# A change to a kernel

A Trainium2 kernel in Tile. Each change is traced through the code before it is run; then its result is given, and at the end why.

## The inputs

From the reference program:

~~~python
kernel_name = 'mk_flamingo_gated_d1_seqx_r4_e39b7e'
~~~

The reference program's inputs, by name, type and shape:

~~~text
x: float32 [8, 512, 256]
ctx_1024: float32 [8, 1601, 256]
g_xattn: float32 [1]
g_ffn: float32 [1]
L0_xattn_Wq: float32 [256, 256]
L0_xattn_Wk: float32 [256, 256]
L0_xattn_Wv: float32 [256, 256]
L0_xattn_Wo: float32 [256, 256]
L0_ffn_router_w: float32 [8, 256]
L0_ffn_w1: float32 [8, 256, 1024]
L0_ffn_w2: float32 [8, 1024, 256]
~~~

## The kernel

This version passes the check below.

~~~python
from contextlib import ExitStack
import concourse.bass as bass
import concourse.tile as tile
from concourse import mybir
from concourse._compat import with_exitstack
F32 = mybir.dt.float32
F32R = mybir.dt.float32r
I32 = mybir.dt.int32
U32 = mybir.dt.uint32
AF = mybir.ActivationFunctionType
ALU = mybir.AluOpType
AX = mybir.AxisListType
PS = bass.MemoryType.PSUM
DR = bass.MemoryType.DRAM
N, D, L, H, DH = 512, 256, 1601, 16, 16
E, HID = 8, 1024
NLT = 13
CH = [(0, 384), (384, 384), (768, 384), (1152, 449)]
LAG = 2
AHEAD = 3
BLK = 256
EPS = 1e-5
@with_exitstack
def gated_xattn_moe(ctx: ExitStack, tc, x, ctxT, g1, g2, wqT, wkT, wvT, woT, rwT, w1, w2, cmat, crow, out):
    nc = tc.nc
    B = x.shape[0]
    T = B * N
    CAP = T
    NROW = E * CAP + BLK
    NBLK = (2 * T + E * (BLK - 1)) // BLK
    def pe(ins):
        tc.keep_in_program_order(ins)
    xnt = nc.dram_tensor("xn_table", (T + 128, D), F32).ap()
    lst = nc.dram_tensor("slot_list", (NROW, 2), I32).ap()
    const = ctx.enter_context(tc.tile_pool(name="const", bufs=1))
    ident = const.tile([128, 128], F32, name="ident")
    nc.sync.dma_start(out=ident, in_=cmat[0])
    upper = const.tile([128, 128], F32, name="upper")
    nc.sync.dma_start(out=upper, in_=cmat[1])
    ones = const.tile([128, 128], F32, name="ones")
    nc.gpsimd.memset(ones, 1.0)
    rows = const.tile([128, 3, 64], F32, name="rows")
    nc.sync.dma_start(out=rows, in_=crow)
    iota8 = rows[:, 0, 0:E]
    ebase = rows[:, 1, 0:E]
    iotab = rows[:, 2, 0:NBLK]
    pidf = rows[:, 0, 63:64]
    mhalf = const.tile([128, 4], F32, name="mhalf")
    nc.gpsimd.memset(mhalf, -0.5)
    tg = const.tile([128, 2], F32, name="tg")
    nc.sync.dma_start(out=tg[:, 0:1], in_=g1.rearrange("(a b) -> a b", a=1).to_broadcast([128, 1]))
    nc.sync.dma_start(out=tg[:, 1:2], in_=g2.rearrange("(a b) -> a b", a=1).to_broadcast([128, 1]))
    nc.scalar.activation(tg, tg, AF.Tanh)
    cum = const.tile([128, E], F32, name="cum")
    nc.gpsimd.memset(cum, 0.0)
    actx = ExitStack()
    w = actx.enter_context(tc.tile_pool(name="w", bufs=1))
    ws = {}
    for nm, src in (("q", wqT), ("k", wkT), ("v", wvT), ("o", woT)):
        t = w.tile([128, 2, D], F32, name="w" + nm)
        nc.sync.dma_start(out=t, in_=src.rearrange("(k p) f -> p k f", p=128))
        ws[nm] = t
    rw = w.tile([128, 2, E], F32, name="rw")
    nc.sync.dma_start(out=rw, in_=rwT.rearrange("(k p) e -> p k e", p=128))
    li = w.tile([128, NROW // 128, 2], I32, name="li")
    nc.gpsimd.memset(li.rearrange("p a c -> p (a c)"), 0)
    nc.vector.tensor_scalar(li[:, :, 0], li[:, :, 0], pidf, float(T), ALU.add, ALU.add)
    nc.sync.dma_start(out=lst.rearrange("(a p) c -> p a c", p=128), in_=li)
    z = w.tile([128, D], F32, name="z")
    nc.gpsimd.memset(z, 0.0)
    nc.sync.dma_start(out=xnt[T:T + 128, :], in_=z)
    nc.sync.dma_start(out=out[T:T + 128, :], in_=z)
    NQ = 4
    qzs = []
    for i in range(NQ):
        t = w.tile([128, 4, N], F32R, name=f"qz{i}")
        nc.vector.memset(t.rearrange("p a n -> p (a n)").bitcast(F32), 0.0)
        qzs.append(t)
    vxs = []
    for i in range(2):
        t = w.tile([128, NLT, H, DH + 1], F32, name=f"vx{i}")
        nc.gpsimd.memset(t[:, :, :, DH], 1.0)
        vxs.append(t)
    NV = LAG + 2
    vps = []
    for i in range(NV):
        t = w.tile([128, 4, 32], F32, name=f"vp{i}")
        nc.gpsimd.memset(t.rearrange("p a n -> p (a n)"), 0.0)
        vps.append(t)
    dpool = actx.enter_context(tc.tile_pool(name="dscr", bufs=2, space=DR))
    cpool = actx.enter_context(tc.tile_pool(name="ctx", bufs=3))
    kstp = actx.enter_context(tc.tile_pool(name="kst", bufs=3))
    ktp = actx.enter_context(tc.tile_pool(name="kt", bufs=4))
    xp = actx.enter_context(tc.tile_pool(name="xp", bufs=1))
    sm = actx.enter_context(tc.tile_pool(name="sm", bufs=4))
    ep = actx.enter_context(tc.tile_pool(name="ep", bufs=LAG + 1))
    sps = actx.enter_context(tc.tile_pool(name="sps", bufs=3, space=PS))
    avp = actx.enter_context(tc.tile_pool(name="avp", bufs=1, space=PS))
    mps = actx.enter_context(tc.tile_pool(name="mps", bufs=1, space=PS))
    KT, QZ, XT = {}, {}, {}
    def misc(name):
        t = mps.tile([128, 512], F32, name=name, tag="misc")
        return t
    def layernorm(src, dst, nm):
        st = sm.tile([128, 4, 6], F32, name="st" + nm, tag="st", bufs=2)
        mv = sm.tile([128, 4, 2], F32, name="mv" + nm, tag="mv", bufs=2)
        for t in range(4):
            nc.vector.bn_stats(st[:, t, :], src[:, t, :])
            nc.vector.bn_aggr(mv[:, t, :], st[:, t, :])
        rs = sm.tile([128, 4], F32, name="rs" + nm, tag="rs", bufs=2)
        nm_ = sm.tile([128, 4], F32, name="nm" + nm, tag="nmn", bufs=2)
        nc.gpsimd.tensor_scalar(rs, mv[:, :, 1], EPS, None, ALU.add)
        nc.gpsimd.tensor_tensor(rs, rs, mhalf, ALU.pow)
        nc.gpsimd.tensor_scalar(nm_, mv[:, :, 0], -1.0, None, ALU.mult)
        for t in range(4):
            nc.gpsimd.tensor_scalar(dst[:, t, :], src[:, t, :], nm_[:, t:t + 1], rs[:, t:t + 1], ALU.add, ALU.mult)
    def transposed(src, dst, k, nm):
        ps = misc(nm)
        for t in range(4):
            pe(nc.tensor.transpose(ps[:, 128 * t:128 * t + 128], src[:, t, 128 * k:128 * k + 128], ident))
        nc.vector.tensor_copy(dst[:, k, :], ps)
    def prep(b):
        xt = xp.tile([128, 4, D], F32, name=f"x{b}", tag="x", bufs=2)
        nc.sync.dma_start(out=xt, in_=x[b].rearrange("(t p) d -> p t d", p=128))
        XT[b] = xt
        cts = []
        for c, (o, n) in enumerate(CH):
            ct = cpool.tile([128, 2, 449], F32, name=f"ct{b}_{c}", tag="ct")
            nc.sync.dma_start(out=ct[:, :, 0:n], in_=ctxT[b].rearrange("(k p) l -> p k l", p=128)[:, :, o:o + n])
            cts.append(ct)
            if c == 2:
                break
        xn = xp.tile([128, 4, D], F32, name=f"xn{b}", tag="xn")
        layernorm(xt, xn, f"a{b}")
        yield
        xnT = xp.tile([128, 2, N], F32, name=f"xnT{b}", tag="xnT")
        for k in range(2):
            transposed(xn, xnT, k, f"tp{b}_{k}")
            yield
        qd = dpool.tile([2, D, N], F32, name=f"qd{b}", tag="qd")
        for m in range(2):
            ps = misc(f"qp{b}_{m}")
            for k in range(2):
                pe(nc.tensor.matmul(ps, ws["q"][:, k, 128 * m:128 * m + 128], xnT[:, k, :], start=k == 0, stop=k == 1))
            qs = kstp.tile([128, 2, N], F32R, name=f"qs{b}_{m}", tag="kst")
            nc.scalar.activation(qs[:, 0, :], ps, AF.Copy, scale=-1.0 / 16.0)
            nc.vector.scalar_tensor_tensor(qs[:, 1, :], ps, -1.0 / 16.0, qs[:, 0, :].bitcast(F32), ALU.mult, ALU.subtract)
            nc.sync.dma_start(out=qd[:, 128 * m:128 * m + 128, :].rearrange("a p n -> p a n"), in_=qs.bitcast(F32))
            yield
        kd = dpool.tile([2, D, L], F32, name=f"kd{b}", tag="kd")
        vx = vxs[b % 2]
        for c, (o, n) in enumerate(CH):
            if c == 3:
                ct = cpool.tile([128, 2, 449], F32, name=f"ct{b}_{c}", tag="ct")
                nc.sync.dma_start(out=ct[:, :, 0:n], in_=ctxT[b].rearrange("(k p) l -> p k l", p=128)[:, :, o:o + n])
                cts.append(ct)
            ct = cts[c]
            for m in range(2):
                ps = misc(f"kp{b}_{c}_{m}")
                for k in range(2):
                    pe(nc.tensor.matmul(ps[:, 0:n], ws["k"][:, k, 128 * m:128 * m + 128], ct[:, k, 0:n], start=k == 0, stop=k == 1))
                ks = kstp.tile([128, 2, N], F32R, name=f"ks{b}_{c}_{m}", tag="kst")
                nc.scalar.copy(ks[:, 0, 0:n], ps[:, 0:n])
                nc.vector.tensor_tensor(ks[:, 1, 0:n], ps[:, 0:n], ks[:, 0, 0:n].bitcast(F32), ALU.subtract)
                nc.sync.dma_start(out=kd[:, 128 * m:128 * m + 128, o:o + n].rearrange("a p l -> p a l"), in_=ks[:, :, 0:n].bitcast(F32))
                yield
            lts = list(range(o // 128, o // 128 + 3)) + ([12] if c == 3 else [])
            for g in range(0, len(lts), 2):
                sub = lts[g:g + 2]
                ps = misc(f"vq{b}_{c}_{g}")
                for i, lt in enumerate(sub):
                    r = min(128, L - 128 * lt)
                    lo = 128 * lt - o
                    for k in range(2):
                        pe(nc.tensor.matmul(ps[0:r, 256 * i:256 * i + 256], ct[:, k, lo:lo + r], ws["v"][:, k, :], start=k == 0, stop=k == 1))
                rr = [min(128, L - 128 * lt) for lt in sub]
                if len(set(rr)) == 1:
                    nc.vector.tensor_copy(vx[0:rr[0], sub[0]:sub[0] + len(sub), :, 0:DH],
                                          ps[0:rr[0], 0:256 * len(sub)].rearrange("p (s h d) -> p s h d", s=len(sub), d=DH))
                else:
                    for i, lt in enumerate(sub):
                        nc.vector.tensor_copy(vx[0:rr[i], lt, :, 0:DH], ps[0:rr[i], 256 * i:256 * i + 256].rearrange("p (h d) -> p h d", d=DH))
                yield
        SRC[b] = (kd, qd)
    SRC = {}
    loaded = set()
    s_done = set()
    def load_heads():
        for b in SRC:
            for hg in range(4):
                if (b, hg) in loaded or (b > 0 and (b - 1, hg) not in s_done):
                    continue
                loaded.add((b, hg))
                kd, qd = SRC[b]
                kt = ktp.tile([128, 2, L], F32R, name=f"kt{b}_{hg}", tag="kt")
                qz = qzs[hg]
                for par in range(2):
                    for r in range(4):
                        p0 = 64 * par + 16 * r
                        s = kd[r // 2, 64 * hg:64 * hg + 64, :].rearrange("(p a d) l -> a d p l", p=2, a=2)[par]
                        nc.sync.dma_start(out=kt[p0:p0 + 16, :, :].bitcast(F32), in_=s)
                        s = qd[r % 2, 64 * hg:64 * hg + 64, :].rearrange("(p a d) n -> a d p n", p=2, a=2)[par]
                        nc.sync.dma_start(out=qz[p0:p0 + 16].rearrange("q (p a) n -> q a p n", a=2)[:, par].bitcast(F32), in_=s)
                KT[b, hg] = kt
                QZ[b, hg] = qz
                if b > 0:
                    return
    AN = {}
    def post_hg(b, hg, avs):
        if hg == 0:
            an = xp.tile([128, 4, D], F32, name=f"an{b}", tag="an")
            AN[b] = an
        ps = misc(f"avt{b}_{hg}")
        for t in range(4):
            pe(nc.tensor.transpose(ps[:, 128 * t:128 * t + 128], avs[:, 128 * t:128 * t + 128], ident))
        v = ps.rearrange("p (t j c) -> p t j c", t=4, j=4)
        rd = sm.tile([128, 4, 4], F32, name=f"rd{b}_{hg}", tag="rd", bufs=2)
        nc.vector.reciprocal(rd, v[:, :, :, DH])
        nc.vector.tensor_tensor(AN[b][:, :, 64 * hg:64 * hg + 64].rearrange("p t (j d) -> p t j d", d=DH), v[:, :, :, 0:DH],
                                rd.unsqueeze(3).to_broadcast([128, 4, 4, DH]), ALU.mult)
        yield
        if hg == 3:
            yield from post(b)
    def post(b):
        an, xt = AN[b], XT[b]
        anT = xp.tile([128, 2, N], F32, name=f"anT{b}", tag="xnT2")
        for k in range(2):
            transposed(an, anT, k, f"at{b}_{k}")
            yield
        x1 = xp.tile([128, 4, D], F32, name=f"x1{b}", tag="x1")
        for g in range(2):
            ps = misc(f"op{b}_{g}")
            for i in range(2):
                t = 2 * g + i
                for k in range(2):
                    pe(nc.tensor.matmul(ps[:, 256 * i:256 * i + 256], anT[:, k, 128 * t:128 * t + 128], ws["o"][:, k, :], start=k == 0, stop=k == 1))
            nc.vector.scalar_tensor_tensor(x1[:, 2 * g:2 * g + 2, :].rearrange("p a d -> p (a d)"), ps, tg[:, 0:1],
                                           xt[:, 2 * g:2 * g + 2, :].rearrange("p a d -> p (a d)"), ALU.mult, ALU.add)
            yield
        nc.sync.dma_start(out=out[N * b:N * b + N, :].rearrange("(t p) d -> p t d", p=128), in_=x1)
        xn = xp.tile([128, 4, D], F32, name=f"xm{b}", tag="an")
        layernorm(x1, xn, f"f{b}")
        nc.sync.dma_start(out=xnt[N * b:N * b + N, :].rearrange("(t p) d -> p t d", p=128), in_=xn)
        yield
        xnT = xp.tile([128, 2, N], F32, name=f"xmT{b}", tag="xnT2")
        for k in range(2):
            transposed(xn, xnT, k, f"xt{b}_{k}")
            yield
        ps = misc(f"lg{b}")
        for t in range(4):
            for k in range(2):
                pe(nc.tensor.matmul(ps[:, E * t:E * t + E], xnT[:, k, 128 * t:128 * t + 128], rw[:, k, :], start=k == 0, stop=k == 1))
        lg = sm.tile([128, 4, E], F32, name=f"lgs{b}", tag="lg", bufs=2)
        nc.vector.tensor_copy(lg.rearrange("p t e -> p (t e)"), ps[:, 0:4 * E])
        yield
        mx = sm.tile([128, 4, 8], F32, name=f"mx{b}", tag="mx", bufs=2)
        ix = sm.tile([128, 4, 8], U32, name=f"ix{b}", tag="ix", bufs=2)
        for t in range(4):
            nc.vector.max(mx[:, t, :], lg[:, t, :])
            nc.vector.max_index(ix[:, t, :], mx[:, t, :], lg[:, t, :])
        ixf = sm.tile([128, 2, 4], F32, name=f"ixf{b}", tag="ixf", bufs=2)
        nc.vector.tensor_copy(ixf, ix[:, :, 0:2].rearrange("p t k -> p k t"))
        oh = sm.tile([128, 2, 4, E], F32, name=f"oh{b}", tag="oh", bufs=2)
        for k in range(2):
            nc.vector.tensor_tensor(oh[:, k], iota8.unsqueeze(1).to_broadcast([128, 4, E]),
                                    ixf[:, k, :].unsqueeze(2).to_broadcast([128, 4, E]), ALU.is_equal)
        ms = sm.tile([128, 4, E], F32, name=f"ms{b}", tag="ms", bufs=2)
        nc.gpsimd.tensor_tensor(ms, oh[:, 0], oh[:, 1], ALU.add)
        cs = sm.tile([128, 4, E], F32, name=f"cs{b}", tag="cs", bufs=2)
        for t in range(4):
            nc.gpsimd.tensor_copy(cs[:, t, :], cum)
            nc.gpsimd.tensor_tensor(cum, cum, ms[:, t, :], ALU.add)
        yield
        ps = misc(f"rk{b}")
        for t in range(4):
            pe(nc.tensor.matmul(ps[:, E * t:E * t + E], upper, ms[:, t, :], start=True, stop=False))
            pe(nc.tensor.matmul(ps[:, E * t:E * t + E], ones, cs[:, t, :], start=False, stop=True))
        rk = sm.tile([128, 4, E], F32, name=f"rks{b}", tag="rk", bufs=2)
        nc.vector.tensor_tensor(rk, ps[:, 0:4 * E].rearrange("p (t e) -> p t e", e=E), ebase.unsqueeze(1).to_broadcast([128, 4, E]), ALU.add)
        yield
        for k in range(2):
            nc.gpsimd.tensor_tensor(oh[:, k], oh[:, k], rk, ALU.mult)
        df = sm.tile([128, 2, 4], F32, name=f"df{b}", tag="df", bufs=2)
        nc.vector.tensor_reduce(df, oh, AX.X, ALU.add)
        di = sm.tile([128, 8], I32, name=f"di{b}", tag="di", bufs=2)
        nc.vector.tensor_copy(di, df.rearrange("p k t -> p (k t)"))
        ee = sm.tile([128, 4], F32, name=f"ee{b}", tag="ee", bufs=2)
        nc.gpsimd.tensor_tensor(ee, mx[:, :, 1], mx[:, :, 0], ALU.subtract)
        nc.scalar.activation(ee, ee, AF.Exp)
        wt = sm.tile([128, 2, 4], F32, name=f"wt{b}", tag="wt", bufs=2)
        nc.gpsimd.tensor_scalar(wt[:, 0, :], ee, 1.0, None, ALU.add)
        nc.vector.reciprocal(wt[:, 0, :], wt[:, 0, :])
        nc.gpsimd.tensor_tensor(wt[:, 1, :], ee, wt[:, 0, :], ALU.mult)
        en = sm.tile([128, 8, 2], I32, name=f"en{b}", tag="en", bufs=2)
        nc.gpsimd.tensor_scalar(en[:, :, 1].bitcast(F32), wt.rearrange("p k t -> p (k t)"), tg[:, 1:2], None, ALU.mult)
        for t in range(4):
            nc.gpsimd.tensor_scalar(en[:, t::4, 0], pidf.to_broadcast([128, 2]), float(N * b + 128 * t), None, ALU.add)
        for i in range(8):
            nc.gpsimd.indirect_dma_start(out=lst, out_offset=bass.IndirectOffsetOnAxis(di[:, i:i + 1], 0),
                                         in_=en[:, i, :], in_offset=None, bounds_check=NROW - 1, oob_is_err=False)
            if i % 2:
                yield
    def run_all(g):
        for _ in g:
            pass
    work = []
    def step(n=1):
        for _ in range(n):
            while work:
                try:
                    next(work[0])
                    break
                except StopIteration:
                    work.pop(0)
    run_all(prep(0))
    load_heads()
    its = [(b, hg, lt) for b in range(B) for hg in range(4) for lt in range(NLT)]
    NP = 2 * len(its)
    S, ET = {}, {}
    av = [None]
    def rows_of(lt):
        return min(128, L - 128 * lt)
    def emit_s(p):
        if p >= NP:
            return
        b, hg, lt = its[p // 2]
        pr = p % 2
        r = rows_of(lt)
        s = sps.tile([128, 2, N], F32, name=f"s{p}", tag="s")
        S[p] = s
        for h in range(2):
            pe(nc.tensor.matmul(s[0:r, h, :], KT[b, hg][:, pr, 128 * lt:128 * lt + r], QZ[b, hg][:, 2 * pr + h, :], start=True, stop=True))
        if lt == NLT - 1 and pr == 1:
            s_done.add((b, hg))
    def emit_av(it):
        if it < 0 or it >= len(its):
            return
        b, hg, lt = its[it]
        r = rows_of(lt)
        if lt == 0:
            a = avp.tile([128, N], F32, name=f"av{it}", tag="av")
            av[0] = a
        for j in range(4):
            pe(nc.tensor.matmul(av[0][32 * j:32 * j + 32, :], vps[it % NV][0:r, j, :], ET[it][0:r, j, :], start=lt == 0, stop=lt == NLT - 1))
        del ET[it]
        if lt == NLT - 1:
            avs = sm.tile([128, N], F32, name=f"avs{it}", tag="avs", bufs=2)
            nc.scalar.copy(avs, av[0])
            work.insert(0, post_hg(b, hg, avs))
    for p in range(AHEAD):
        emit_s(p)
    for p in range(NP + 2 * LAG):
        it, pr = p // 2, p % 2
        if p < NP:
            b, hg, lt = its[it]
            r = rows_of(lt)
            if hg == 0 and lt == 0 and pr == 0 and b + 1 < B:
                work.append(prep(b + 1))
            if pr == 0:
                e = ep.tile([128, 4, N], F32, name=f"e{it}", tag="e")
                ET[it] = e
                rc = sm.tile([128, 4], F32, name=f"rc{it}", tag="rc")
            s = S.pop(p)
            nm = sm.tile([128, 2], F32, name=f"nm{p}", tag="nm")
            nc.vector.tensor_reduce(nm[0:r], s[0:r], AX.X, ALU.min)
            for h in range(2):
                j = 2 * pr + h
                nc.scalar.activation(ET[it][0:r, j, :], s[0:r, h, :], AF.Exp, bias=nm[0:r, h:h + 1], scale=-1.0, accum_out=rc[0:r, j:j + 1])
            if pr == 1:
                nc.vector.reciprocal(rc[0:r], rc[0:r])
                nc.gpsimd.tensor_tensor(vps[it % NV][0:r, :, 0:DH + 1], vxs[b % 2][0:r, lt, 4 * hg:4 * hg + 4, :],
                                        rc[0:r].unsqueeze(2).to_broadcast([r, 4, DH + 1]), ALU.mult)
        emit_s(p + AHEAD)
        if pr == 0:
            emit_av(it - LAG)
        else:
            step()
            load_heads()
    while work:
        step()
    actx.close()
    fctx = ExitStack()
    fc = fctx.enter_context(tc.tile_pool(name="fc", bufs=1))
    wp = fctx.enter_context(tc.tile_pool(name="fw", bufs=2))
    fp = fctx.enter_context(tc.tile_pool(name="fp", bufs=2))
    tps = fctx.enter_context(tc.tile_pool(name="tps", bufs=2, space=PS))
    hps = fctx.enter_context(tc.tile_pool(name="hps", bufs=3, space=PS))
    yps = fctx.enter_context(tc.tile_pool(name="yps", bufs=2, space=PS))
    ps = tps.tile([128, 512], F32, name="cnt", tag="t")
    pe(nc.tensor.matmul(ps[:, 0:E], ones, cum, start=True, stop=True))
    ci = fc.tile([128, E], I32, name="ci")
    nc.vector.tensor_scalar(ci, ps[:, 0:E], float(BLK - 1), None, ALU.add)
    nc.vector.tensor_scalar(ci, ci, 8, None, ALU.arith_shift_right)
    nb = fc.tile([128, E], F32, name="nb")
    nc.vector.tensor_copy(nb, ci)
    cb = fc.tile([128, E], F32, name="cb")
    nc.vector.tensor_copy(cb[:, 0:1], nb[:, 0:1])
    for e in range(1, E):
        nc.vector.tensor_tensor(cb[:, e:e + 1], cb[:, e - 1:e], nb[:, e:e + 1], ALU.add)
    be = fc.tile([128, NBLK], F32, name="be")
    bs = fc.tile([128, NBLK], F32, name="bs")
    tmp = fc.tile([128, NBLK], F32, name="tmp")
    nc.vector.memset(be, 0.0)
    nc.vector.memset(bs, 0.0)
    for e in range(E):
        nc.vector.tensor_scalar(tmp, iotab, cb[:, e:e + 1], None, ALU.is_ge)
        nc.vector.tensor_tensor(be, be, tmp, ALU.add)
        nc.vector.scalar_tensor_tensor(bs, tmp, nb[:, e:e + 1], bs, ALU.mult, ALU.add)
    nc.vector.tensor_tensor(bs, iotab, bs, ALU.subtract)
    nc.vector.tensor_scalar(bs, bs, float(BLK), None, ALU.mult)
    nc.vector.scalar_tensor_tensor(bs, be, float(CAP), bs, ALU.mult, ALU.add)
    bi = fc.tile([128, 2, NBLK], I32, name="bi")
    nc.vector.tensor_scalar(bi[:, 0, :], bs, float(E * CAP), None, ALU.min)
    nc.vector.tensor_scalar(bi[:, 1, :], be, float(E - 1), None, ALU.min)
    st = {}
    sp_last = [None]
    def pin_sp(n0):
        for ins in list(nc.cur_bb.bb.instructions)[n0:]:
            if ins.engine == mybir.EngineType.SP:
                if sp_last[0] is not None:
                    tc.add_manual_dep(ins, sp_last[0], mybir.DependencyInfo(mybir.DependencyClass.NoSync, mybir.DependencyReason.DATA), reason="order")
                sp_last[0] = ins.name
    def load(i):
        n0 = len(nc.cur_bb.bb.instructions)
        row = nc.sync.value_load(bi[0:1, 0, i:i + 1], min_val=0, max_val=E * CAP)
        ex = nc.sync.value_load(bi[0:1, 1, i:i + 1], min_val=0, max_val=E - 1)
        ids = fp.tile([128, 2, 2], I32, name=f"ids{i}", tag="ids", bufs=4)
        nc.sync.dma_start(out=ids, in_=lst[bass.DynSlice(row, BLK), :].rearrange("(s p) c -> p s c", p=128))
        wa = wp.tile([128, 2, HID], F32, name=f"wa{i}", tag="wa")
        nc.sync.dma_start(out=wa, in_=w1[bass.DynSlice(ex, 1), :, :].rearrange("o (k p) h -> p (o k) h", p=128))
        wb = wp.tile([128, 8, D], F32, name=f"wb{i}", tag="wb")
        nc.sync.dma_start(out=wb, in_=w2[bass.DynSlice(ex, 1), :, :].rearrange("o (k p) h -> p (o k) h", p=128))
        pin_sp(n0)
        xr = fp.tile([128, 2, D], F32, name=f"xr{i}", tag="xr")
        for s in range(2):
            nc.gpsimd.indirect_dma_start(out=xr[:, s, :], out_offset=None, in_=xnt, in_offset=bass.IndirectOffsetOnAxis(ids[:, s, 0:1], 0),
                                         bounds_check=T + 127, oob_is_err=False)
        was = wp.tile([128, 2, 2, HID], F32R, name=f"was{i}", tag="was")
        wbs = wp.tile([128, 2, 8, D], F32R, name=f"wbs{i}", tag="wbs")
        for src, dst in ((wa.rearrange("p k h -> p (k h)"), was.rearrange("p a k h -> p a (k h)")),
                         (wb.rearrange("p k h -> p (k h)"), wbs.rearrange("p a k h -> p a (k h)"))):
            nc.scalar.copy(dst[:, 0, :], src)
            nc.gpsimd.tensor_tensor(dst[:, 1, :], src, dst[:, 0, :].bitcast(F32), ALU.subtract)
        st[i] = (ids, xr, was, wbs)
    def xpose(i):
        ids, xr, was, wbs = st[i]
        ps = tps.tile([128, 512], F32, name=f"xps{i}", tag="t")
        for k in range(2):
            for s in range(2):
                pe(nc.tensor.transpose(ps[:, 256 * k + 128 * s:256 * k + 128 * s + 128], xr[:, s, 128 * k:128 * k + 128], ident))
        xs = fp.tile([128, 2, 2, BLK], F32R, name=f"xs{i}", tag="xs")
        nc.vector.tensor_copy(xs[:, 0].rearrange("p k n -> p (k n)"), ps)
        nc.vector.tensor_tensor(xs[:, 1].rearrange("p k n -> p (k n)"), ps, xs[:, 0].rearrange("p k n -> p (k n)").bitcast(F32), ALU.subtract)
        st[i] = (ids, xs, was, wbs)
    def gemm1(i):
        ids, xs, was, wbs = st[i]
        hs = fp.tile([128, 2, 8, BLK], F32R, name=f"hs{i}", tag="hs")
        for g in range(4):
            ps = hps.tile([128, 2, BLK], F32, name=f"hp{i}_{g}", tag="h")
            for u in range(2):
                m = 2 * g + u
                n = 0
                for k in range(2):
                    for a, c in ((0, 0), (0, 1), (1, 0)):
                        pe(nc.tensor.matmul(ps[:, u, :], was[:, a, k, 128 * m:128 * m + 128], xs[:, c, k, :], start=n == 0, stop=n == 5))
                        n += 1
            gl = fp.tile([128, 2, BLK], F32, name=f"gl{i}_{g}", tag="gl", bufs=3)
            nc.scalar.activation(gl, ps, AF.Gelu)
            nc.vector.tensor_copy(hs[:, 0, 2 * g:2 * g + 2, :], gl)
            nc.vector.tensor_tensor(hs[:, 1, 2 * g:2 * g + 2, :], gl, hs[:, 0, 2 * g:2 * g + 2, :].bitcast(F32), ALU.subtract)
        st[i] = (ids, hs, wbs)
    def gemm2(i):
        ids, hs, wbs = st.pop(i)
        ps = yps.tile([128, 2, D], F32, name=f"yp{i}", tag="y")
        ys = fp.tile([128, 2, D], F32, name=f"ys{i}", tag="ys")
        for s in range(2):
            n = 0
            for k in range(8):
                for a, c in ((0, 0), (0, 1), (1, 0)):
                    pe(nc.tensor.matmul(ps[:, s, :], hs[:, a, k, 128 * s:128 * s + 128], wbs[:, c, k, :], start=n == 0, stop=n == 23))
                    n += 1
            nc.vector.tensor_scalar(ys[:, s, :], ps[:, s, :], ids[:, s, 1:2].bitcast(F32), None, ALU.mult)
            nc.gpsimd.indirect_dma_start(out=out, out_offset=bass.IndirectOffsetOnAxis(ids[:, s, 0:1], 0), in_=ys[:, s, :], in_offset=None,
                                         bounds_check=T + 127, oob_is_err=True, compute_op=ALU.add)
    load(0)
    xpose(0)
    load(1)
    gemm1(0)
    for i in range(NBLK):
        if i + 1 < NBLK:
            xpose(i + 1)
            gemm1(i + 1)
        gemm2(i)
        if i + 2 < NBLK:
            load(i + 2)
    fctx.close()
_INS = ["x", "ctx_1024", "g_xattn", "g_ffn", "L0_xattn_Wq", "L0_xattn_Wk", "L0_xattn_Wv", "L0_xattn_Wo", "L0_ffn_router_w", "L0_ffn_w1", "L0_ffn_w2"]
def _layout(inputs):
    import numpy as np
    c = np.ascontiguousarray
    B = inputs["x"].shape[0]
    a = {
        "x": c(inputs["x"]),
        "ctxT": c(np.transpose(inputs["ctx_1024"], (0, 2, 1))),
        "g1": c(inputs["g_xattn"]),
        "g2": c(inputs["g_ffn"]),
        "wqT": c(np.transpose(inputs["L0_xattn_Wq"])),
        "wkT": c(np.transpose(inputs["L0_xattn_Wk"])),
        "wvT": c(np.transpose(inputs["L0_xattn_Wv"])),
        "woT": c(np.transpose(inputs["L0_xattn_Wo"])),
        "rwT": c(np.transpose(inputs["L0_ffn_router_w"])),
        "w1": c(inputs["L0_ffn_w1"]),
        "w2": c(inputs["L0_ffn_w2"]),
    }
    cm = np.zeros((2, 128, 128), np.float32)
    cm[0] = np.eye(128)
    cm[1] = np.triu(np.ones((128, 128)), 1)
    cr = np.zeros((128, 3, 64), np.float32)
    cr[:, 0, 0:E] = np.arange(E)
    cr[:, 0, 63] = np.arange(128)
    cr[:, 1, 0:E] = np.arange(E) * (B * N)
    cr[:, 2, :] = np.arange(64)
    a["cmat"], a["crow"] = cm, cr
    return a
def kernel(**inputs):
    import numpy as np
    import concourse.bacc as bacc
    from concourse.bass_utils import run_bass_kernel_spmd
    arrays = _layout({k: np.asarray(inputs[k]) for k in _INS})
    B = arrays["x"].shape[0]
    nc = bacc.Bacc("TRN2", target_bir_lowering=False, num_devices=1)
    args = [nc.dram_tensor(k, a.shape, mybir.dt.from_np(a.dtype), kind="ExternalInput").ap() for k, a in arrays.items()]
    o = nc.dram_tensor("out", (B * N + 128, D), F32, kind="ExternalOutput").ap()
    with tile.TileContext(nc) as tc:
        gated_xattn_moe(tc, *args, o)
    r = run_bass_kernel_spmd(nc, [arrays], core_ids=[0])
    return r.results[0]["out"][:B * N].reshape(B, N, D)
~~~

## The check

Each version is built for the chip and then run in the instruction-level simulator with its race detector on. The run must end, and the outputs must be finite and agree with the reference within bounds. A version can fail by a data race, a semaphore race, a deadlock, NaN or inf, wrong values, a read of memory that it has not written, or a refusal by the build. The simulator fills memory that was never written with NaN and refuses most reads of bytes that still belong to an earlier tile. Tile gives a tile its slot at its first write; tiles of one tag take their slots in the order in which the code first writes them, while other ready work may be reordered; a deadlock over slots is found when the kernel is built.

## Change 1, to the kernel above

~~~diff
--- before.py
+++ after.py
@@ -89,7 +89,7 @@
         vps.append(t)
     dpool = actx.enter_context(tc.tile_pool(name="dscr", bufs=2, space=DR))
     cpool = actx.enter_context(tc.tile_pool(name="ctx", bufs=3))
-    kstp = actx.enter_context(tc.tile_pool(name="kst", bufs=3))
+    kstp = actx.enter_context(tc.tile_pool(name="kst", bufs=2))
     ktp = actx.enter_context(tc.tile_pool(name="kt", bufs=4))
     xp = actx.enter_context(tc.tile_pool(name="xp", bufs=1))
     sm = actx.enter_context(tc.tile_pool(name="sm", bufs=4))
@@ -119,6 +119,9 @@
         for t in range(4):
             pe(nc.tensor.transpose(ps[:, 128 * t:128 * t + 128], src[:, t, 128 * k:128 * k + 128], ident))
         nc.vector.tensor_copy(dst[:, k, :], ps)
+    def split(src, dst, n):
+        nc.gpsimd.tensor_scalar(dst[:, 0, 0:n], src[:, 0:n], 1.0, 0.0, ALU.mult, ALU.add)
+        nc.gpsimd.tensor_tensor(dst[:, 1, 0:n], src[:, 0:n], dst[:, 0, 0:n].bitcast(F32), ALU.subtract)
     def prep(b):
         xt = xp.tile([128, 4, D], F32, name=f"x{b}", tag="x", bufs=2)
         nc.sync.dma_start(out=xt, in_=x[b].rearrange("(t p) d -> p t d", p=128))
@@ -142,11 +145,14 @@
             ps = misc(f"qp{b}_{m}")
             for k in range(2):
                 pe(nc.tensor.matmul(ps, ws["q"][:, k, 128 * m:128 * m + 128], xnT[:, k, :], start=k == 0, stop=k == 1))
+                if k == 0:
+                    yield -0.9
+            qr = kstp.tile([128, N], F32, name=f"qr{b}_{m}", tag="kraw", bufs=2)
+            nc.scalar.activation(qr, ps, AF.Copy, scale=-1.0 / 16.0)
             qs = kstp.tile([128, 2, N], F32R, name=f"qs{b}_{m}", tag="kst")
-            nc.scalar.activation(qs[:, 0, :], ps, AF.Copy, scale=-1.0 / 16.0)
-            nc.vector.scalar_tensor_tensor(qs[:, 1, :], ps, -1.0 / 16.0, qs[:, 0, :].bitcast(F32), ALU.mult, ALU.subtract)
+            split(qr, qs, N)
             nc.sync.dma_start(out=qd[:, 128 * m:128 * m + 128, :].rearrange("a p n -> p a n"), in_=qs.bitcast(F32))
-            yield
+            yield 0.9
         kd = dpool.tile([2, D, L], F32, name=f"kd{b}", tag="kd")
         vx = vxs[b % 2]
         for c, (o, n) in enumerate(CH):
@@ -159,11 +165,14 @@
                 ps = misc(f"kp{b}_{c}_{m}")
                 for k in range(2):
                     pe(nc.tensor.matmul(ps[:, 0:n], ws["k"][:, k, 128 * m:128 * m + 128], ct[:, k, 0:n], start=k == 0, stop=k == 1))
+                    if k == 0:
+                        yield -0.7
+                kr = kstp.tile([128, N], F32, name=f"kr{b}_{c}_{m}", tag="kraw", bufs=2)
+                nc.scalar.copy(kr[:, 0:n], ps[:, 0:n])
                 ks = kstp.tile([128, 2, N], F32R, name=f"ks{b}_{c}_{m}", tag="kst")
-                nc.scalar.copy(ks[:, 0, 0:n], ps[:, 0:n])
-                nc.vector.tensor_tensor(ks[:, 1, 0:n], ps[:, 0:n], ks[:, 0, 0:n].bitcast(F32), ALU.subtract)
+                split(kr, ks, n)
                 nc.sync.dma_start(out=kd[:, 128 * m:128 * m + 128, o:o + n].rearrange("a p l -> p a l"), in_=ks[:, :, 0:n].bitcast(F32))
-                yield
+                yield 0.7
             lts = list(range(o // 128, o // 128 + 3)) + ([12] if c == 3 else [])
             for g in range(0, len(lts), 2):
                 sub = lts[g:g + 2]
@@ -173,6 +182,8 @@
                     lo = 128 * lt - o
                     for k in range(2):
                         pe(nc.tensor.matmul(ps[0:r, 256 * i:256 * i + 256], ct[:, k, lo:lo + r], ws["v"][:, k, :], start=k == 0, stop=k == 1))
+                    if i == 0 and len(sub) > 1:
+                        yield -0.9
                 rr = [min(128, L - 128 * lt) for lt in sub]
                 if len(set(rr)) == 1:
                     nc.vector.tensor_copy(vx[0:rr[0], sub[0]:sub[0] + len(sub), :, 0:DH],
@@ -180,7 +191,7 @@
                 else:
                     for i, lt in enumerate(sub):
                         nc.vector.tensor_copy(vx[0:rr[i], lt, :, 0:DH], ps[0:rr[i], 256 * i:256 * i + 256].rearrange("p (h d) -> p h d", d=DH))
-                yield
+                yield 0.9
         SRC[b] = (kd, qd)
     SRC = {}
     loaded = set()
@@ -206,6 +217,7 @@
                 if b > 0:
                     return
     AN = {}
+    scattered = [False]
     def post_hg(b, hg, avs):
         if hg == 0:
             an = xp.tile([128, 4, D], F32, name=f"an{b}", tag="an")
@@ -234,9 +246,11 @@
                 t = 2 * g + i
                 for k in range(2):
                     pe(nc.tensor.matmul(ps[:, 256 * i:256 * i + 256], anT[:, k, 128 * t:128 * t + 128], ws["o"][:, k, :], start=k == 0, stop=k == 1))
+                if i == 0:
+                    yield -0.9
             nc.vector.scalar_tensor_tensor(x1[:, 2 * g:2 * g + 2, :].rearrange("p a d -> p (a d)"), ps, tg[:, 0:1],
                                            xt[:, 2 * g:2 * g + 2, :].rearrange("p a d -> p (a d)"), ALU.mult, ALU.add)
-            yield
+            yield 0.9
         nc.sync.dma_start(out=out[N * b:N * b + N, :].rearrange("(t p) d -> p t d", p=128), in_=x1)
         xn = xp.tile([128, 4, D], F32, name=f"xm{b}", tag="an")
         layernorm(x1, xn, f"f{b}")
@@ -296,22 +310,34 @@
         for t in range(4):
             nc.gpsimd.tensor_scalar(en[:, t::4, 0], pidf.to_broadcast([128, 2]), float(N * b + 128 * t), None, ALU.add)
         for i in range(8):
-            nc.gpsimd.indirect_dma_start(out=lst, out_offset=bass.IndirectOffsetOnAxis(di[:, i:i + 1], 0),
-                                         in_=en[:, i, :], in_offset=None, bounds_check=NROW - 1, oob_is_err=False)
-            if i % 2:
-                yield
+            sc = nc.gpsimd.indirect_dma_start(out=lst, out_offset=bass.IndirectOffsetOnAxis(di[:, i:i + 1], 0),
+                                              in_=en[:, i, :], in_offset=None, bounds_check=NROW - 1, oob_is_err=False)
+            if scattered[0]:
+                tc.declare_no_dep(sc.ins, group="slots", reason="every row of the list is written by one scatter")
+            tc.add_to_no_dep_group("slots", sc.ins)
+            scattered[0] = True
+            yield 0.3
     def run_all(g):
         for _ in g:
             pass
-    work = []
-    def step(n=1):
-        for _ in range(n):
-            while work:
-                try:
-                    next(work[0])
-                    break
-                except StopIteration:
-                    work.pop(0)
+    work, late = [], []
+    credit = [0.0]
+    cur = [None]
+    def step():
+        credit[0] = min(credit[0] + 0.85, 1.5)
+        while credit[0] > 0:
+            if cur[0] is None:
+                if not work and not late:
+                    return
+                cur[0] = (work or late)[0]
+            try:
+                c = next(cur[0])
+                credit[0] -= 0.45 if c is None else abs(c)
+                if c is None or c > 0:
+                    cur[0] = None
+            except StopIteration:
+                (work if cur[0] in work else late).remove(cur[0])
+                cur[0] = None
     run_all(prep(0))
     load_heads()
     its = [(b, hg, lt) for b in range(B) for hg in range(4) for lt in range(NLT)]
@@ -346,7 +372,7 @@
         if lt == NLT - 1:
             avs = sm.tile([128, N], F32, name=f"avs{it}", tag="avs", bufs=2)
             nc.scalar.copy(avs, av[0])
-            work.insert(0, post_hg(b, hg, avs))
+            work.append(post_hg(b, hg, avs))
     for p in range(AHEAD):
         emit_s(p)
     for p in range(NP + 2 * LAG):
@@ -354,8 +380,8 @@
         if p < NP:
             b, hg, lt = its[it]
             r = rows_of(lt)
-            if hg == 0 and lt == 0 and pr == 0 and b + 1 < B:
-                work.append(prep(b + 1))
+            if hg == 0 and lt == LAG and pr == 0 and b + 1 < B:
+                late.append(prep(b + 1))
             if pr == 0:
                 e = ep.tile([128, 4, N], F32, name=f"e{it}", tag="e")
                 ET[it] = e
@@ -376,7 +402,7 @@
         else:
             step()
             load_heads()
-    while work:
+    while work or late:
         step()
     actx.close()
     fctx = ExitStack()
~~~

### Trace

1. Hunks in order.
 - `kst` pool: bufs 3 to 2.
 - New `split(src, dst, n)`: two GpSimd ops writing `dst[:, 0]` and `dst[:, 1]`.
 - Q part of `prep`: `yield -0.9` between the two matmuls; new tile `qr` (tag `kraw`, bufs 2) filled by ScalarE; `split` replaces a ScalarE write and a VectorE op; closing yield 0.9.
 - K part: the same with `kr` and 0.7.
 - V part and the output projection in `post`: a negative yield after `i == 0`, closing 0.9.
 - Scatters into `lst`: `declare_no_dep` and `add_to_no_dep_group` under group "slots"; a yield 0.3 after each.
 - `step` becomes a credit scheduler with lists `work` and `late` and a current generator `cur`.
 - `post_hg` is appended instead of put in front; `prep(b + 1)` goes to `late` at `lt == LAG`; the tail loop drains both lists.

2. Pool space. `kst` held 3 × 2·512·4 = 12288 bytes per partition. Now it holds 2 × 4096 plus `kraw` 2 × 2048 = 12288. No growth, so the space question closes by the sum.

3. Operands of `split`. Both inputs are `qr`/`kr`, which are SBUF tiles, and the outputs are SBUF. The Trainium skill's PSUM page bars GpSimd from PSUM; PSUM is read only by `nc.scalar.activation(qr, ps, ...)` and `nc.scalar.copy(kr[:, 0:n], ps[:, 0:n])`. The ops mult/add and subtract are elementwise. Shapes: `src[:, 0:n]` and `dst[:, 0, 0:n]` are both [128, n]. Written before read: the ScalarE op fills 0:n (N for q), `split` reads 0:n, and the DMA reads `ks[:, :, 0:n]`. With n = 384 the columns from 384 up stay unwritten and unread. No NaN source.

4. Values of `split`. Is the high part still rounded to F32R? `dst[:, 0]` is an F32R tile written by a multiply by 1.0 and add of 0.0; the second op subtracts that stored value through `.bitcast(F32)`, so hi + lo reconstructs the source whatever the rounding of the first write. If the write rounds, hi is exact to the PE and lo carries the rest, as before. GpSimd already writes F32R in `load` (`dst[:, 1, :]`). How the GpSimd write rounds for F32R is not printed, so a small doubt stays on precision. The q scale -1/16 is a power of two, so taking it before the split changes nothing.

5. `kst` with two slots. `qs0`, `qs1`, `ks0`... are each written by `split` and read by one DMA. The third waits for the first one's DMA, which waits on nothing later. `kraw` is released by the two GpSimd ops. All edges point back in program order, so no cycle.

6. PSUM tile `misc`, bufs 1, now held across a negative yield. Could another generator take `misc` midway and deadlock, since its first PE write would wait on the unfinished tile? In `step`, `if c is None or c > 0: cur[0] = None`; a negative c leaves `cur[0]`, so the next `next` goes to the same generator. Each positive or bare yield comes after the evacuation of `ps`. The main loop between steps uses only `sps` and `avp`. Closed by the sign test.

7. Accumulation bits. K=0 with start, then S or AV matmuls, then K=1 without. Banks: `sps` 3 × 2 = 6, `avp` 1, `misc` 1, total 8, all separate. The intervening starts clear only their own bank, as the PSUM page of the Trainium skill has it. In V and projection the yield falls after the `i == 0` group has stopped, so the `i == 1` start clears only bits of a finished group. Closed.

8. Does `prep(b + 1)` finish in time? `emit_s(p + 3)` reads `KT[b+1, 0]` when p = 104(b+1) − 3, local iteration 50, pr 1, before that iteration's `step`. So the load must occur by local iteration 49.
 Prep cost: 0.45 + 2·0.45 + q 2·1.8 = 3.6 + k 8·1.4 = 11.2 + v. For v, chunks 0 to 2 have groups of 2 and 1: 1.8 + 0.9 = 2.7 each, 8.1; chunk 3 has two groups of 2: 3.6; together 11.7. Total 27.85.
 Work ahead of it: `post_hg(b-1, 3)` arrives at local iteration 1 (`emit_av(it - LAG)`), costing 0.45 plus `post`: 0.9 + 3.6 + 0.45 + 0.9 + 0.45 + 0.45 + 0.45 + 8·0.3 = 9.6. The `post_hg` of groups 0, 1, 2 come at 14, 27, 40: 1.35. Sum 27.85 + 10.05 + 1.35 = 39.25.

9. Supply: 0.85 per iteration from iteration 1. While busy, the loop runs until credit is at most 0, so the 1.5 cap never bites after the first step, and idle credit before is above 0. Completion including the free `StopIteration` call is sure once 0.85n > 39.25, so by n = 47 (39.95), iteration 47 at the latest. `load_heads()` follows `step()` in the iteration of completion and loads (b+1, 0), since `(b, 0)` is in `s_done`. The next two iterations load groups 1 and 2; group 3 follows its last S. Limit 49, so at least two iterations spare. For b = 0 the load is 27.85 + 1.35 from iteration 2, earlier still. No `KeyError`.

10. Order between generators. `late` is entered only when `work` is empty, so `prep(b+1)` starts after `post(b-1)`: 10.05 / 0.85 ends at iteration 12. Tile `x{b+1}` takes the slot of `x{b-1}`, last read in `post(b-1)`; fine. Tag `an`: `an{b}` is first written by `post_hg(b, 0)` at iteration 14 or later, and FIFO order puts it after `post(b-1)`'s reads of `xm{b-1}`. Tag `avs`, bufs 2: each is read at the next free step, before two more are made. `layernorm` tags `st`, `mv`, `rs`, `nmn` are used without an inner yield. `vxs[(b+1) % 2]` was last read in the loop of b − 1. Closed by list order.

11. End. The last `post_hg` is appended at p = NP + 2, inside `range(NP + 2 * LAG)`; `while work or late` adds 0.85 each turn and terminates. `run_all(prep(0))` ignores yielded numbers.

12. Scatters without mutual edges. Can two write one row? The destination is `ebase` plus the rank within the expert, with `cum` carried over batches, and top-1 and top-2 experts differ, so each (token, k) has its own row. The Trainium skill's DMA page says unordered DMAs may land in any order; with distinct rows that is harmless. That page also notes read-modify-write for transfers under 512 B, which the 8-byte rows fall under; it does not say neighbours are lost for plain writes.

13. Edges that must remain: the `li` fill before every scatter, and every scatter before `ids`. The first scatter is not declared (`if scattered[0]`), so it keeps its wait on the fill; the declarations of the later scatters name only the group "slots". The fill and the `ids` reads are not members of "slots", so their edges lie outside the declaration. How the dependency tracker keeps several group writers for a later reader is left out of the printed lines. `di` and `en` reads stay tracked on their own tiles.

14. Weighing. Scheduling, PSUM holding and space close with numbers. The riskiest new access is the `ids` read of `lst` after the unordered scatters; what closes it is that only scatters join the group through `add_to_no_dep_group("slots", sc.ins)`, with distinct rows from `rk`. Residual doubt: a race there, or F32R rounding on GpSimd. The forecast is a pass.

Verdict before the run: it passes the check (chance of passing: 82 in 100).

### Result

The version passed the check.

## Why change 1 passed

A near version deadlocked:

~~~text
DeadlockException: Deadlock detected!
Tile x2_1838 (needed by I-1839, InstDMACopy from kernel.py::127) is waiting for a slot of tag 'x' of pool 'xp' (bufs=2); all of that tag's slots are held by x0_144, x1_417.
Tile avt0_0_825 (needed by I-826, InstMatmult from kernel.py::227) is waiting for a slot of tag 'misc' of pool 'mps' (bufs=1); all of that tag's slots are held by kp1_1_1_798.
Tile e16_863 (needed by I-867, InstActivation from kernel.py::386) is waiting for a slot of tag 'e' of pool 'ep' (bufs=3); all of that tag's slots are held by e13_769, e14_800, e15_833.
[cut]
~~~

From that version to this one (the hunks that bear on the fault; 5 others are left out):

~~~diff
--- before.py
+++ after.py
@@ -167,5 +167,5 @@
                     pe(nc.tensor.matmul(ps[:, 0:n], ws["k"][:, k, 128 * m:128 * m + 128], ct[:, k, 0:n], start=k == 0, stop=k == 1))
                     if k == 0:
-                        yield 0.7
+                        yield -0.7
                 kr = kstp.tile([128, N], F32, name=f"kr{b}_{c}_{m}", tag="kraw", bufs=2)
                 nc.scalar.copy(kr[:, 0:n], ps[:, 0:n])
@@ -321,14 +321,22 @@
         for _ in g:
             pass
-    work = []
+    work, late = [], []
     credit = [0.0]
+    cur = [None]
     def step():
         credit[0] = min(credit[0] + 0.85, 1.5)
-        while work and credit[0] > 0:
+        while credit[0] > 0:
+            if cur[0] is None:
+                if not work and not late:
+                    return
+                cur[0] = (work or late)[0]
             try:
-                c = next(work[0])
-                credit[0] -= 0.45 if c is None else c
+                c = next(cur[0])
+                credit[0] -= 0.45 if c is None else abs(c)
+                if c is None or c > 0:
+                    cur[0] = None
             except StopIteration:
-                work.pop(0)
+                (work if cur[0] in work else late).remove(cur[0])
+                cur[0] = None
     run_all(prep(0))
     load_heads()
@@ -365,5 +373,5 @@
             avs = sm.tile([128, N], F32, name=f"avs{it}", tag="avs", bufs=2)
             nc.scalar.copy(avs, av[0])
-            work.insert(0, post_hg(b, hg, avs))
+            work.append(post_hg(b, hg, avs))
     for p in range(AHEAD):
         emit_s(p)
~~~

The weakest place is the one-slot PSUM tag `misc`, now held across a yield between two matmuls of one accumulation. What keeps it right is that `step` stores the generator in `cur[0]` and after a yield releases it only under `if c is None or c > 0`, while the hold is marked `yield -0.7`. The next step therefore resumes the same `prep`, which finishes and evacuates its tile before another generator can ask for `misc`.

The near version shows what this prevents. There the K part did `yield 0.7`, `step` called `next(work[0])`, and `work.insert(0, post_hg(b, hg, avs))` put a new generator in front. The message names the pair: `avt0_0_825` waits for `misc`, held by `kp1_1_1_798`. `pe` keeps PE instructions in program order, so the unfinished second `kp1_1_1` matmul stands behind the `avt0_0` transpose: a cycle. The waits for `e16` (AV matmuls behind that transpose) and `x2` (`x0`, still to be read in `post`) are likely consequences.

In the passing version `post_hg` is appended to `work`, but `(work or late)[0]` still prefers it to a `prep` in `late`, so the sign test does the work. The rule comes from the code and the message.

The trace in hindsight. The forecast was right, and step 6 decided it: the sign test keeps `misc` with one generator. The recount agrees: 12288 bytes before and after; eight PSUM banks; prep 27.85, total 39.25, and at 0.85 a step 47 steps give 39.95 while 46 give 39.1.

Steps 4 and 13 rested on unprinted matters: GpSimd rounding to F32R, and the dependency tracker's handling of the group. The pass settles both for the simulator, the first within the check's bounds. Step 12's doubt, 8-byte scatters below the 512 B at which the Trainium skill's DMA page mentions read-modify-write, stays open for a chip: not run.

To carry over. When a generator scheduler gains a yield inside the life of a tile from a one-slot pool, check that nothing else needing that tag can be resumed before the tile is evacuated, especially where the engine's instructions are kept in program order.
